# A change to a kernel

A Trainium2 kernel in raw Bass. Each change is traced through the code before it is run; then its result is given, and at the end why.

## The inputs

The reference program's inputs, by name, type and shape:

~~~text
x: float32 [12500, 64]
src: int32 [412500]
dst: int32 [412500]
edge_attr_4: float32 [412500, 4]
L0_gnn_weight: float32 [64, 64]
L1_gnn_Wm1: float32 [132, 64]
L1_gnn_bm1: float32 [64]
L1_gnn_gm1: float32 [64]
L1_gnn_betm1: float32 [64]
L1_gnn_Wm2: float32 [64, 64]
L1_gnn_bm2: float32 [64]
L1_gnn_gm2: float32 [64]
L1_gnn_betm2: float32 [64]
L1_gnn_Wu1: float32 [128, 64]
L1_gnn_bu1: float32 [64]
L1_gnn_gu1: float32 [64]
L1_gnn_betu1: float32 [64]
L1_gnn_Wu2: float32 [64, 64]
L1_gnn_bu2: float32 [64]
L1_gnn_gu2: float32 [64]
L1_gnn_betu2: float32 [64]
~~~

## The kernel

This version passes the check below. Parts that the changes do not touch are left out, as marked.

~~~python
from contextlib import ExitStack
import numpy as np
import concourse.bass as bass
from concourse import mybir
F32 = mybir.dt.float32
BF16 = mybir.dt.bfloat16
I32 = mybir.dt.int32
ALU = mybir.AluOpType
ACT = mybir.ActivationFunctionType
AX = mybir.AxisListType.X
ds = bass.ds
P = 128
N, D, E = 12500, 64, 412500
NCH = -(-N // P)
NC = NCH + 1
NFAKE = NCH * P
NROW = NC * P
COLS = 3224
LASTE = E - (P - 1) * COLS
UNIT = 31
RB = 8 * UNIT
NRB = COLS // RB
PIECE = COLS // 4
REC = 8
TB = 16
NBLK = -(-(COLS + 2 * NC) // TB)
# ... lines 27 to 40 stand in the diff
def build(nc, x, src, dst, attr, w0t, wm1, bm1, gm1, betm1, wm2, bm2, gm2, betm2,
          wu1, bu1, gu1, betu1, wu2, bu2, gu2, betu2, out):
    ctx = ExitStack()
    dram = lambda name, shape, dt: nc.dram_tensor(name, shape, dt, kind="Internal").ap()
    rec_d = dram("rec_d", ((NBLK + 2) * P * TB, REC), F32)
    ids_d = dram("ids_d", (TCOL * P,), I32)
    h0_d = dram("h0_d", (NROW, ROW), F32)
    rows_d = dram("rows_d", (NBLK + 2, P, TB * ROW), F32)
# ... lines 49 to 51 left out
    with ctx:
# ... lines 53 to 55 left out
        def sem(name):
            s = nc.alloc_semaphore(name)
            phase_sems.append(s)
            return s
# ... lines 60 to 65 left out
        HA = sb("HA", [P, NC * (D + AGW)])
        HB = HA[:, 0:NC * D]
        AG = HA[:, NC * D:NC * (D + AGW)]
# ... lines 69 to 79 left out
        top = [0]
        def take(words, dt=F32):
            a = big[:, top[0]:top[0] + words]
            top[0] += words
            assert top[0] <= BIG, top[0]
            return a if dt == F32 else a.bitcast(dt)
        ps = ctx.enter_context(nc.psum_tensor("ps", [P, 4096], F32))
        passed = {e: nc.alloc_semaphore(f"passed_{e}") for e in ("v", "a", "p", "t", "s")}
        def hold(eng, who, s, value):
            eng.wait_ge(s, value)
            eng.sem_inc(passed[who], 1)
        def chain(eng, s, loop=False):
            k = [0]
            def link(ins):
                k[0] += 1
                ins.then_inc(s, 1)
                eng.wait_ge(s, k[0])
            def done():
                eng.wait_ge(s, k[0])
                eng.sem_inc(s, -k[0])
            return (link, done) if loop else (link, k)
        def chunks_of(eng, t):
            _, c = nc.values_load_multi_w_load_instructions(
                ids[0:1, ds(t, 8)], engines=[eng.engine], min_val=0, max_val=NC - 1,
                skip_runtime_bounds_check_because="ids is clamped to NC - 1 where it is made")
            return c
        def bcast(a, n):
            return a.unsqueeze(2).to_broadcast([a.shape[0], a.shape[1], n])
        s_c, s_p, s_ld = sem("c_v"), sem("c_p"), sem("c_ld")
        with nc.Block() as block:
            @block.gpsimd
            def _(gp):
                gp.iota(iota_i[:, :], [[1, P]], base=0, channel_multiplier=0).then_inc(s_p, 1)
# ... lines 113 to 117 left out
                gp.affine_select(out=ident[:, :], in_=ident[:, :], compare_op=ALU.not_equal, fill=1.0,
                                 base=0, pattern=[[-1, P]], channel_multiplier=1).then_inc(s_p, 1)
                gp.affine_select(out=padrow[:, :], in_=padrow[:, :], compare_op=ALU.is_gt, fill=1.0,
                                 base=N, pattern=[[-P, NCH]], channel_multiplier=-1).then_inc(s_p, 1)
                for n, off in enumerate((-D, 0, D)):
                    gp.affine_select(out=fold[:, :], in_=fold[:, :], compare_op=ALU.not_equal, fill=1.0,
                                     base=off, pattern=[[-1, P]], channel_multiplier=1).then_inc(s_p, 1)
                    gp.wait_ge(s_p, 8 + n)
            @block.vector
            def _(v):
                v.memset(X[:, :, :], 0.0).then_inc(s_c, 1)
                v.memset(HB[:, :], 0.0).then_inc(s_c, 1)
                v.memset(AG[:, :], 0.0).then_inc(s_c, 1)
                v.wait_ge(s_p, 10)
                v.tensor_copy(iota_f[:, :], iota_i[:, :]).then_inc(s_c, 1)
                v.tensor_copy(iota_b[:, :], iota_i[:, :]).then_inc(s_c, 1)
                v.tensor_copy(ident_b[:, :], ident[:, :]).then_inc(s_c, 1)
            @block.sync
            def _(sp):
                sp.wait_ge(s_c, 1)
                full = (NCH - 1) * P
                sp.dma_start(X[:, 0:NCH - 1, :], x[0:full, :].rearrange("(c p) d -> p c d", p=P)).then_inc(s_ld, 16)
                sp.dma_start(X[0:N - full, NCH - 1, :], x[full:N, :]).then_inc(s_ld, 16)
                sp.wait_ge(s_ld, 32)
# ... lines 142 to 172 left out
        top[0] = 0
# ... lines 174 to 180 left out
        s_v, s_a, s_t, s_w, s_st = (sem(f"n0_{k}") for k in "vatws")
        g_in, g_tr, g_cp, g_mm, g_out = (sem(f"n0g_{k}") for k in ("in", "tr", "cp", "mm", "out"))
# ... lines 183 to 188 left out
            def _(sp):
                sp.wait_ge(s_w, 1)
                for h in range(2):
                    sp.dma_start(wblk[h * D:(h + 1) * D, h * D:(h + 1) * D], w0t).then_inc(s_st, 16)
                sp.wait_ge(s_v, 82)
                sp.dma_start(h0_d.rearrange("(c p) w -> p c w", p=P), ROWS).then_inc(s_st, 16)
                sp.wait_ge(s_st, 48)
# ... lines 196 to 282 left out
        top[0] = 0
        s_i = HB[:, 0:COLS].bitcast(I32)
        d_i = AG[:, 0:COLS].bitcast(I32)
        S = AG[:, COLS:COLS + COLS // 2].bitcast(BF16)
# ... lines 287 to 307 left out
        tgrid_i, idc_i = take(TCOL, I32), take(TCOL, I32)
# ... lines 309 to 315 left out
        s_v, s_cnt, s_cntd, s_tot, s_mm, s_pool, s_ld, s_bl, s_rk, s_clr, s_blank, s_ids, s_init = (
            sem(f"so_{k}") for k in ("v", "cnt", "cntd", "tot", "mm", "pool", "ld", "bl", "rk", "clr", "blank", "ids", "init"))
        s_r, s_p, s_q = (sem(f"so_{k}") for k in ("chain", "pos", "step"))
        att_in = [sem(f"so_att{b}") for b in range(2)]
        st_rdy = [sem(f"so_stage{b}") for b in range(2)]
        scat = [sem(f"so_scatter{b}") for b in range(2)]
        sc_free = [sem(f"so_free{b}") for b in range(2)]
        with nc.Block() as block:
            @block.sync
            def _(sp):
# ... lines 326 to 330 left out
                sp.dma_start(rec_d.rearrange("(k p t) w -> p k (t w)", p=P, t=TB),
                             blank.unsqueeze(1).to_broadcast([P, NBLK + 2, TB * REC])).then_inc(s_blank, 16)
# ... lines 333 to 337 left out
                for r in range(NRB):
                    if r >= 2:
                        sp.wait_ge(st_rdy[1], 4 * (UPR // 2) * (r - 1))
                    c0, b = r * RB, r % 2
                    n = min(RB, LASTE - c0)
                    sp.dma_start(attb[b][0:P - 1, :], attr[0:(P - 1) * COLS, :].rearrange("(p j) w -> p j w", p=P - 1)[
                        :, c0:c0 + RB, :].rearrange("p j w -> p (j w)")).then_inc(att_in[b], 16)
# ... lines 345 to 351 left out
            def _(v):
# ... lines 353 to 360 left out
                for b in range(2):
                    v.memset(rec_stage[b], 0.0).then_inc(s_clr, 1)
                v.memset(zc, 0.0).then_inc(s_clr, 1)
# ... lines 364 to 368 left out
                with v.Fori(0, NC) as c:
# ... lines 370 to 372 left out
                    v.sem_inc(s_cnt, -1)
                v.sem_inc(s_cntd, 1)
# ... lines 375 to 379 left out
                v.wait_ge(s_clr, 3)
# ... lines 381 to 386 left out
                v.wait_ge(s_pool, 3)
                v.tensor_copy(tgrid, tgrid_i).then_inc(s_tot, 1)
# ... lines 389 to 395 left out
                with v.Fori(0, NRB) as r:
                    link, done = chain(v, s_r, loop=True)
# ... lines 398 to 401 left out
                    v.sem_inc(s_p, -K3 - 1)
                    with v.Fori(0, NC // K3) as c:
# ... lines 404 to 420 left out
                        v.sem_inc(s_q, -5 * K3)
# ... lines 422 to 430 left out
                    v.sem_inc(s_rk, 1)
            @block.tensor
            def _(t):
                t.wait_ge(s_cntd, 1)
                t.wait_ge(s_pool, 2)
                t.matmul(ps[:, 0:NC], ones[:, :], cnt, start=True, stop=True).then_inc(s_mm, 1)
                t.matmul(ps[:, 512:512 + NC], tri, cnt, start=True, stop=True).then_inc(s_mm, 1)
            @block.scalar
            def _(a):
                a.wait_ge(s_clr, 2)
                a.wait_ge(s_v, 6)
                def stage_unit(r, u, b, ab):
                    hold(a, "a", sc_free[b], r * (UPR // 2) + u + 1)
                    c0 = u * (2 * UNIT) + b * UNIT
                    a.activation(ix_stage[b], s_i[:, ds(r * RB + c0, UNIT)], ACT.Copy).then_inc(st_rdy[b], 1)
                    a.activation(rec_stage3[b][:, :, 0], SL[:, ds(r * RB + c0, UNIT)], ACT.Copy).then_inc(st_rdy[b], 1)
                    a.activation(rec_stage3[b][:, :, 1], d_i[:, ds(r * RB + c0, UNIT)], ACT.Copy).then_inc(st_rdy[b], 1)
                    a.activation(rec_stage3[b][:, :, 2:6],
                                 attb[ab][:, ds(c0 * 4, UNIT * 4)].rearrange("p (j w) -> p j w", w=4),
                                 ACT.Copy).then_inc(st_rdy[b], 1)
# ... lines 451 to 460 left out
            @block.gpsimd
            def _(gp):
                gp.memset(tri, 0.0).then_inc(s_pool, 1)
# ... lines 464 to 470 stand in the diff
                def scatter(b, n):
                    hold(gp, "p", st_rdy[b], n * 4 + 4)
                    for j in range(UNIT):
                        gp.indirect_dma_start(rec_d, bass.IndirectOffsetOnAxis(ix_stage[b][:, j:j + 1], 0),
                                              rec_stage[b][:, j * REC:(j + 1) * REC], None).then_inc(scat[b], 16)
                def release(b, n):
                    hold(gp, "p", scat[b], n * (16 * UNIT) + 16 * UNIT)
                    gp.sem_inc(sc_free[b], 1)
# ... lines 479 to 499 left out
        class Pass:
            def __init__(self, name, row):
# ... lines 502 to 507 left out
                two = lambda k: [sem(f"{name}_{k}{b}") for b in range(2)]
                self.rec_in, self.idx_rdy, self.gath, self.g_free, self.stored, self.oh, self.ot_used = (
                    two(k) for k in ("rec", "idx", "gath", "gfree", "stored", "onehot", "oused"))
                self.ot_done, self.ot_cp, self.xs_done, self.xs_free = (
                    sem(f"{name}_{k}") for k in ("otdone", "otcp", "xsdone", "xsfree"))
        def load_records(sp, q, extra=()):
            for b in range(2):
                sp.dma_start(q.rec[b], rec_blk[b]).then_inc(q.rec_in[b], 16)
# ... lines 516 to 546 left out
        def turn_onehots(t, q, b, i, k):
# ... lines 548 to 554 left out
            t.sem_inc(q_used, 1)
        def copy_onehots(a, q, k):
            hold(a, "a", q.ot_done, k + 1)
            hold(a, "a", q.xs_done, k + 1)
            for n in range(2):
                last = a.activation(q.OT[:, n * 1024:(n + 1) * 1024], OTP[:, n * 1024:(n + 1) * 1024], ACT.Copy)
            last.then_inc(q.ot_cp, 1)
        def src_rows(t, q, k, table, squares=None):
# ... lines 563 to 571 stand in the diff
                                 start=(s == 0), stop=(s == 2))
                if squares is not None:
# ... lines 574 to 576 left out
        top[0] = 0
        T0 = take(NC * 3 * D // 2 + 8, BF16)[:, 0:NC * 3 * D]
        T0q = T0.rearrange("p (c q d) -> p c q d", q=3, d=D)
        T2 = take((NC * 3 + 1) // 2, BF16)[:, 0:NC * 3]
        T2q = T2.rearrange("p (c q d) -> p c q d", q=3, d=1)
        mark0 = top[0]
        R0 = take(NC * ROW).rearrange("p (c w) -> p c w", w=ROW)
        R0t = AG[:, 0:NC * D].rearrange("p (c d) -> p c d", d=D)
        q2t = take(NC).unsqueeze(2)
        s_v, s_in = sem("t0_v"), sem("t0_in")
        with nc.Block() as block:
            @block.sync
            def _(sp):
                sp.dma_start(R0, h0_d.rearrange("(c p) w -> p c w", p=P)).then_inc(s_in, 16)
                sp.wait_ge(s_in, 16)
            @block.vector
            def _(v):
                link, k = chain(v, s_v)
                v.wait_ge(s_in, 16)
                piece3(v, link, R0[:, :, 0:D], R0t, T0q)
# ... lines 597 to 606 stand in the diff
        with nc.Block() as block:
            @block.sync
            def _(sp):
                load_records(sp, q0)
            @block.gpsimd
            def _(gp):
                gathers(gp, q0, h0_d)
            @block.scalar
            def _(a):
                for b in range(2):
                    a.sem_inc(q0.stored[b], 1)
                a.sem_inc(q0.ot_cp, 1)
# ... lines 619 to 630 left out
            def _(t):
                for b in range(2):
                    t.sem_inc(q0.ot_used[b], 1)
                t.sem_inc(q0.xs_done, 1)
                with t.Fori(0, NBLK // 2) as i:
                    for b in range(2):
                        k = i * 2 + b
                        turn_onehots(t, q0, b, i, k)
                        src_rows(t, q0, k, T0, T2)
            @block.vector
            def _(v):
                for b in range(2):
                    v.sem_inc(q0.g_free[b], 1)
                v.sem_inc(q0.xs_free, 1)
                onehots(v, q0, 0, 0)
                with v.Fori(0, NBLK // 2) as i:
                    for b in range(2):
                        k = i * 2 + b
                        G3 = q0.G[b].rearrange("p (t w) -> p t w", w=ROW)
                        onehots(v, q0, 1 - b, i + b)
                        hold(v, "v", q0.gath[b], i * (16 * TB) + 16 * TB)
                        hold(v, "v", q0.xs_done, k + 2)
# ... lines 653 to 667 stand in the diff
        top[0] = mark0
        W3 = take(NT)
        ssq, pn, lp, lm, se, t1, t2, at_ = [take(1) for _ in range(8)]
        s_m, s_v, s_a, s_t = sem("w_m"), sem("w_v"), sem("w_a"), sem("w_t")
        with nc.Block() as block:
            @block.vector
            def _(v):
                link, k = chain(v, s_m)
                link(v.tensor_scalar(W1, XY, -2.0, 1.0, ALU.mult, ALU.add))
                link(v.tensor_tensor(W2, W1, Y2, ALU.add))
                link(v.tensor_tensor(W3, X2a, Y2, ALU.mult))
# ... lines 679 to 681 left out
                link(v.tensor_scalar(R2, X2a, -1.0, 1.0, ALU.mult, ALU.add))
                link(v.tensor_tensor(W1, W2, R2, ALU.mult))
                link(v.tensor_tensor(W1, W1, XY, ALU.mult))
# ... lines 685 to 702 left out
                link(v.tensor_tensor(R2, W1, VAL, ALU.mult))
# ... lines 704 to 712 left out
                link(v.tensor_tensor(t1, t1, at_, ALU.mult))
                link(v.tensor_scalar(R2, R2, t1, None, ALU.mult))
# ... lines 715 to 722 stand in the diff
                a.activation(W1, R2, ACT.Sqrt).then_inc(s_a, 1)
                a.wait_ge(s_v, 6)
                a.activation(W1, R2, ACT.Ln, bias=1.0).then_inc(s_a, 1)
                a.activation(W2, R2, ACT.Ln, bias=1.0, scale=-1.0).then_inc(s_a, 1)
                a.wait_ge(s_v, 11)
                a.activation(W2, R2, ACT.Square, accum_out=ssq).then_inc(s_a, 1)
# ... lines 729 to 734 left out
                a.activation(R2, R2, ACT.Exp, scale=-1.0).then_inc(s_a, 1)
            @block.tensor
            def _(t):
# ... lines 738 to 781 stand in the diff
                    sp.dma_start(G0[b], rows_d[ds(k, 1), :, :].rearrange("k p w -> p (k w)")).then_inc(u0.inn[b], 16)
                    sp.dma_start(u0.rec[b], rec_blk[ds(k, 1), :, :].rearrange("k p w -> p (k w)")).then_inc(u0.inn[b], 16)
                for b in range(2):
# ... lines 785 to 809 stand in the diff
            def _(t):
                for b in range(2):
                    t.sem_inc(u0.freed[b], 1)
                with t.Fori(0, NBLK // 2) as i:
                    for b in range(2):
                        hold(t, "t", u0.oh[b], i * 2 + 2)
                        hold(t, "t", u0.freed[b], i + 1)
                        for n in range(TB):
# ... lines 818 to 826 stand in the diff
        s_v, s_a = sem("m_v"), sem("m_a")
        with nc.Block() as block:
# ... lines 829 to 834 stand in the diff
                link(v.tensor_tensor(U, A3[:, :, 0:D], bcast(t1, D), ALU.mult))
                link(v.tensor_scalar(V, U, 0.0, None, ALU.min))
# ... lines 837 to 847 left out
                link(v.reciprocal(t1, un))
                link(v.tensor_tensor(sc, sc, t1, ALU.mult))
# ... lines 850 to 867 stand in the diff
        T1 = take(NC * 3 * D // 2 + 8, BF16)[:, 0:NC * 3 * D]
        mark1 = top[0]
# ... lines 870 to 875 left out
        s_w, s_wd, s_bd, g_in, g_tr, g_cp, g_mm, g_sp, g_end = (sem(f"n1_{k}") for k in
                                                        ("w", "wd", "bd", "in", "tr", "cp", "mm", "sp", "end"))
        PAB = ps[:, 1024:1024 + CPI * 2 * D].rearrange("p (c w) -> p c w", w=2 * D)
        W = CPI * D
        with nc.Block() as block:
            @block.sync
            def _(sp):
                sp.wait_ge(s_w, 3)
# ... lines 884 to 889 left out
                sp.dma_start(b_d.rearrange("(c p) d -> p c d", p=P),
                             AG[:, 0:NC * D].rearrange("p (c d) -> p c d", d=D)).then_inc(s_bd, 16)
                sp.wait_ge(s_bd, 16)
            @block.vector
            def _(v):
                v.memset(wab, 0.0).then_inc(s_w, 1)
                v.memset(AG[:, NCH * D:NC * D], 0.0).then_inc(s_w, 1)
                v.memset(T1[:, NCH * 3 * D:NC * 3 * D], 0.0).then_inc(s_w, 1)
                v.wait_ge(s_wd, 80)
                with v.Fori(0, NIT) as i:
                    v.tensor_copy(stage, HB[:, ds(i * W, W)]).then_inc(g_in, 1)
                    hold(v, "v", g_mm, i + 1)
                    link, done = chain(v, g_sp, loop=True)
# ... lines 903 to 908 left out
                v.sem_inc(g_end, 1)
            @block.scalar
            def _(a):
                with a.Fori(0, NIT) as i:
                    hold(a, "a", g_tr, i + 1)
                    a.activation(hT, ps[:, 0:W], ACT.Copy).then_inc(g_cp, 1)
# ... lines 915 to 928 left out
        top[0] = mark1
# ... lines 930 to 935 left out
        s_w, s_wd, s_sum, s_rt, s_rcp, s_bn, e_done, e_cp = (sem(f"l1_{k}") for k in
            ("w", "wd", "sum", "rt", "rcp", "bn", "edone", "ecp"))
        e_st = [sem(f"l1_est{b}") for b in range(2)]
        bn_free = [sem(f"l1_bnfree{b}") for b in range(2)]
        rec_used = [sem(f"l1_recused{b}") for b in range(2)]
        with nc.Block() as block:
            @block.sync
            def _(sp):
                sp.wait_ge(s_w, 1)
                for n in range(TB):
                    sp.dma_start(watt[n * REC + 2:n * REC + 6, (n // 2) * P + (n % 2) * D:(n // 2) * P + (n % 2) * D + D],
                                 wm1[2 * D:2 * D + 4, :]).then_inc(s_wd, 16)
                load_records(sp, q1, extra=(rec_used,))
            @block.gpsimd
            def _(gp):
                gathers(gp, q1, b_d)
            @block.scalar
            def _(a):
                for b in range(2):
                    a.sem_inc(e_st[b], 1)
                a.sem_inc(q1.ot_cp, 1)
                indices(a, q1, 0, 0)
                copy_onehots(a, q1, 0)
                def block_of(b, i, k, last=False):
# ... lines 960 to 962 left out
                    a.activation(recT, RECT, ACT.Copy).then_inc(s_rcp, 1)
# ... lines 964 to 968 left out
                    a.activation(E1[b], E1P, ACT.Copy).then_inc(e_cp, 1)
# ... lines 970 to 980 left out
            def _(t):
                for b in range(2):
                    t.sem_inc(q1.ot_used[b], 1)
                t.sem_inc(q1.xs_done, 1)
                t.wait_ge(s_wd, 16 * TB)
                def turn_records(b, k):
                    t.transpose(RECT, q1.rec[b], ident[:, :]).then_inc(s_rt, 1)
                    hold(t, "t", s_rt, k + 1)
                    t.sem_inc(rec_used[b], 1)
# ... lines 990 to 1012 left out
            def _(v):
# ... lines 1014 to 1018 left out
                def statistics(b, i, k):
# ... lines 1020 to 1024 left out
                    v.sem_inc(bn_free[b], 1)
                def add_rows(b, i, k):
# ... lines 1027 to 1030 left out
                    v.sem_inc(q1.g_free[b], 1)
                    v.sem_inc(q1.xs_free, 1)
# ... lines 1033 to 1048 left out
        def batchnorm_edges(name, gamma, beta, scale, shift, bias=None, pad_of=None):
            top[0] = mark1
            mv, sums, g, be, bi, t1, t2 = take(2), take(2), take(1), take(1), take(1), take(1), take(1)
            yp, t3 = take(2), take(1)
            s_v, s_a, s_t, s_d = (sem(f"{name}_{k}") for k in "vatd")
            with nc.Block() as block:
                @block.sync
                def _(sp):
                    n = 0
                    for t_, a_ in ((g, gamma), (be, beta)) + (((bi, bias),) if bias is not None else ()):
                        for h in range(2):
                            sp.dma_start(t_[h * D:(h + 1) * D, :], a_.rearrange("(n a) -> n a", a=1)).then_inc(s_d, 16)
                    sp.wait_ge(s_d, 96 if bias is not None else 64)
                @block.tensor
                def _(t):
                    t.wait_ge(s_v, 5)
                    t.matmul(ps[:, 0:2], fold[:, :], sums, start=True, stop=True).then_inc(s_t, 1)
                    if pad_of is not None:
                        t.matmul(ps[:, 512:513], w2blk[:, :], pad_of[:, :], start=True, stop=True).then_inc(s_t, 1)
                @block.scalar
                def _(a):
                    a.wait_ge(s_v, 15)
                    a.activation(t3, t2, ACT.Sqrt).then_inc(s_a, 1)
                    if pad_of is None:
                        a.wait_ge(s_v, 25)
                        a.activation(zpad[:, :], shift, ACT.Relu).then_inc(s_a, 1)
# ... lines 1075 to 1114 left out
        top[0] = mark1
        E1 = [take(TB * D) for _ in range(2)]
        Z = [take(TB * D) for _ in range(2)]
        s_w, s_wd, s_bn = sem("y_w"), sem("y_wd"), sem("y_bn")
        y_in, y_z, y_mm, y_free = ([sem(f"y_{k}{b}") for b in range(2)] for k in ("in", "z", "mm", "free"))
        def load_e1(sp, b, k, s):
            sp.dma_start(E1[b], e1_d[ds(k, 1), :, :].rearrange("k p w -> p (k w)")).then_inc(s, 16)
        with nc.Block() as block:
            @block.sync
            def _(sp):
                sp.wait_ge(s_w, 1)
                for h in range(2):
                    sp.dma_start(w2blk[h * D:(h + 1) * D, h * D:(h + 1) * D], wm2).then_inc(s_wd, 16)
                for b in range(2):
                    load_e1(sp, b, b, y_in[b])
                with sp.Fori(0, NBLK // 2 - 1) as i:
                    for b in range(2):
                        hold(sp, "s", y_z[b], i + 1)
                        load_e1(sp, b, i * 2 + (2 + b), y_in[b])
            @block.scalar
            def _(a):
                for b in range(2):
                    a.sem_inc(y_mm[b], 1)
                with a.Fori(0, NBLK // 2) as i:
                    for b in range(2):
                        hold(a, "a", y_in[b], i * 16 + 16)
                        hold(a, "a", y_mm[b], i + 1)
                        a.activation(Z[b], E1[b], ACT.Relu, bias=shift1[:, :], scale=scale1[:, :]).then_inc(y_z[b], 1)
            @block.tensor
            def _(t):
                t.wait_ge(s_wd, 32)
                with t.Fori(0, NBLK // 2) as i:
                    for b in range(2):
                        hold(t, "t", y_z[b], i + 1)
                        hold(t, "t", y_free[b], i + 1)
                        for h in range(2):
                            m = t.matmul(ps[:, b * 1024 + h * 512:b * 1024 + (h + 1) * 512], w2blk[:, :],
                                         Z[b][:, h * 512:(h + 1) * 512], start=True, stop=True)
                        m.then_inc(y_mm[b], 1)
            @block.vector
            def _(v):
                v.memset(w2blk[:, :], 0.0).then_inc(s_w, 1)
                for b in range(2):
                    v.sem_inc(y_free[b], 1)
                with v.Fori(0, NBLK // 2) as i:
                    for b in range(2):
# ... lines 1161 to 1164 left out
                        last.then_inc(s_bn, 1)
                        hold(v, "v", s_bn, i * 2 + (b + 1))
                        v.sem_inc(y_free[b], 1)
# ... lines 1168 to 1173 stand in the diff
        s_f, s_tmp = take(P), take(P)
# ... lines 1175 to 1187 stand in the diff
                t.wait_ge(s_v, 2)
                t.matmul(ps[:, 0:P], ones[:, :], t2m, start=True, stop=True)
                t.matmul(ps[:, 512:512 + P], ones[:, :], w2s, start=True, stop=True).then_inc(s_t, 1)
            @block.vector
            def _(v):
                link, k = chain(v, s_v)
                link(v.tensor_scalar(t2m, ident[:, :], scale2[:, :], None, ALU.mult))
                link(v.tensor_scalar(w2s, ident[:, :], shift2[:, :], None, ALU.mult))
                v.wait_ge(s_t, 1)
                link(v.tensor_tensor(w2s, w2blk[:, :], ps[:, 0:P], ALU.mult))
                link(v.memset(ones_b, 1.0))
# ... lines 1199 to 1201 left out
                for q in range(1, 3):
                    link(v.tensor_scalar(s_tmp, s3[:, 0, q, :], ident[:, q:q + 1], None, ALU.mult))
                    link(v.tensor_tensor(s_row, s_row, s_tmp, ALU.add))
# ... lines 1205 to 1210 stand in the diff
            for n in tiles:
                last = eng.tensor_scalar(u1.O[b][:, n * P:(n + 1) * P], iota_f[:, :],
                                         u1.rec[b][:, n * REC:n * REC + 1], None, ALU.is_equal)
            last.then_inc(u1.oh[b], 1)
        with nc.Block() as block:
            @block.gpsimd
            def _(gp):
# ... lines 1218 to 1224 stand in the diff
                with gp.Fori(1, NBLK // 2) as i:
                    for b in range(2):
                        plain(b, i)
            @block.sync
            def _(sp):
                def load(b, k):
                    load_e1(sp, b, k, u1.inn[b])
                    sp.dma_start(u1.rec[b], rec_blk[ds(k, 1), :, :].rearrange("k p w -> p (k w)")).then_inc(u1.inn[b], 16)
                for b in range(2):
                    load(b, b)
                with sp.Fori(0, NBLK // 2 - 1) as i:
                    for b in range(2):
                        hold(sp, "s", u1.oh[b], i * 2 + 2)
                        hold(sp, "s", v_z[b], i + 1)
                        load(b, i * 2 + (2 + b))
            @block.scalar
# ... lines 1241 to 1277 stand in the diff
                    hold(t, "t", u1_msg[b], i + 1)
# ... lines 1279 to 1297 stand in the diff
            def _(v):
# ... lines 1299 to 1305 stand in the diff
                add_sums(v, u1, 0, 0, 0, D, D, AGS[0])
                with v.Fori(1, NBLK // 2) as i:
                    plain(0, i)
                    add_sums(v, u1, 1, i - 1, i * 2 - 1, D, D, AGS[1])
                    plain(1, i)
# ... lines 1311 to 1317 stand in the diff
        stage3 = stage.rearrange("p (c w) -> p c w", w=P)
        uT = take(CPI * P)
        wu1p, wu2p = take(P), take(P)
# ... lines 1321 to 1324 left out
        s_w, s_wd, s_cp, s_bn, s_v, s_a, s_o, s_out = (sem(f"f_{k}") for k in ("w", "wd", "cp", "bn", "v", "a", "o", "out"))
        f_in, f_tr, f_u, f_mm, f_y = (sem(f"f1_{k}") for k in ("in", "tr", "u", "mm", "y"))
# ... lines 1327 to 1340 left out
        with nc.Block() as block:
            @block.sync
            def _(sp):
                sp.wait_ge(s_w, 3)
                sp.dma_start(wu1p[:, 0:D], wu1).then_inc(s_wd, 16)
                sp.dma_start(wu2p[0:D, 0:D], wu2).then_inc(s_wd, 16)
                for n, a_ in enumerate((bu1, bu2, gu1, gu2, betu1, betu2)):
                    sp.dma_start(colp[0:D, n:n + 1], a_.rearrange("(n a) -> n a", a=1)).then_inc(s_wd, 16)
                sp.wait_ge(s_wd, 128)
            @block.vector
# ... lines 1351 to 1356 stand in the diff
                    v.tensor_copy(stage3[:, :, D:P], AG[:, ds(i * WD, WD)].rearrange("p (c d) -> p c d", d=D)
                                  ).then_inc(f_in, 1)
                    hold(v, "v", f_tr, i + 1)
                v.wait_ge(f_y, NIT)
                link, k = chain(v, s_v)
# ... lines 1362 to 1376 left out
            def _(a):
                a.wait_ge(s_wd, 128)
                with a.Fori(0, NIT) as i:
                    hold(a, "a", f_tr, i + 1)
                    a.activation(uT, ps[:, 0:W], ACT.Copy).then_inc(f_u, 1)
                    hold(a, "a", f_mm, i + 1)
                    a.activation(Y1[:, ds(i * W, W)], ps[:, 2048:2048 + W], ACT.Identity, bias=colp[:, 0:1]).then_inc(f_y, 1)
                a.wait_ge(s_v, 3)
                a.activation(t3, t1, ACT.Sqrt).then_inc(s_a, 1)
        f_z, f_mm, f_y = (sem(f"f2_{k}") for k in ("z", "mm", "y"))
        s_v, s_a = sem("f2_v"), sem("f2_a")
        with nc.Block() as block:
            @block.scalar
            def _(a):
                with a.Fori(0, NIT) as i:
                    a.activation(stage, Y1[:, ds(i * W, W)], ACT.Relu, bias=sh1, scale=sc1).then_inc(f_z, 1)
                    hold(a, "a", f_mm, i + 1)
                    a.activation(Y2[:, ds(i * W, W)], ps[:, 0:W], ACT.Identity, bias=colp[:, 1:2]).then_inc(f_y, 1)
                a.wait_ge(s_v, 3)
                a.activation(t3, t1, ACT.Sqrt).then_inc(s_a, 1)
            @block.tensor
            def _(t):
                with t.Fori(0, NIT) as i:
                    hold(t, "t", f_z, i + 1)
                    for o in range(0, W, 512):
                        n = min(512, W - o)
                        m = t.matmul(ps[:, o:o + n], wu2p, stage[:, o:o + n], start=True, stop=True)
                    m.then_inc(f_mm, 1)
                    hold(t, "t", f_y, i + 1)
            @block.vector
            def _(v):
                v.wait_ge(f_y, NIT)
                link, k = chain(v, s_v)
                node_stats(v, link, Y2, mv2, colp[:, 3:4], colp[:, 5:6], sc2, sh2, s_a, 1)
        f_z, f_tr, f_add = (sem(f"f3_{k}") for k in ("z", "tr", "add"))
        with nc.Block() as block:
            @block.scalar
            def _(a):
                with a.Fori(0, NIT) as i:
                    a.activation(stage, Y2[:, ds(i * W, W)], ACT.Relu, bias=sh2, scale=sc2).then_inc(f_z, 1)
                    hold(a, "a", f_add, i + 1)
            @block.tensor
            def _(t):
                with t.Fori(0, NIT) as i:
                    hold(t, "t", f_z, i + 1)
                    for c in range(CPI):
                        m = t.transpose(ps[:, c * P:(c + 1) * P], stage[:, c * P:(c + 1) * P], ident[:, :])
                    m.then_inc(f_tr, 1)
            @block.vector
            def _(v):
                XF = X[:, :, :].rearrange("p c d -> p (c d)")
                with v.Fori(0, NIT) as i:
                    hold(v, "v", f_tr, i + 1)
                    o = XF[:, ds(i * WD, WD)].rearrange("p (c d) -> p c d", d=D)
                    v.tensor_tensor(o, o, ps[:, 0:W].rearrange("p (c w) -> p c w", w=P)[:, :, 0:D], ALU.add
                                    ).then_inc(f_add, 1)
            @block.sync
            def _(sp):
                sp.wait_ge(f_add, NIT)
                full = (NCH - 1) * P
                sp.dma_start(out[0:full, :].rearrange("(c p) d -> p c d", p=P), X[:, 0:NCH - 1, :]).then_inc(s_out, 16)
                sp.dma_start(out[full:N, :], X[0:N - full, NCH - 1, :]).then_inc(s_out, 16)
                sp.wait_ge(s_out, 32)
# ... lines 1440 to 1461 left out
~~~

## The check

Each version is built for the chip and then run in the instruction-level simulator with its race detector on. The run must end, and the outputs must be finite and agree with the reference within bounds. A version can fail by a data race, a semaphore race, a deadlock, NaN or inf, wrong values, a read of memory that it has not written, or a refusal by the build. The simulator fills memory that was never written with NaN and refuses most reads of bytes that still belong to an earlier tile.

## Change 1, to the kernel above

~~~diff
--- before.py
+++ after.py
@@ -27,14 +27,15 @@
 NBLK += NBLK % 2
 NT = NBLK * TB
 SLOTS = NT * P
-TCOL = -(-NT // P)
+NPR = NT // 2
+TCOL = -(-NPR // P)
 ROW = 68
 INVLAM, SQ, LAM, REAL = D, D + 1, D + 2, D + 3
 NIT = 7
 CPI = NCH // NIT
 AGW = D + 1
 EPS = 1e-5
-BIG = 26500
+BIG = 28900
 CLIP = float(np.float32(1.0 - 1e-7))
 MAXNORM = 1.0 - 0.004
 assert COLS == NRB * RB and NCH == NIT * CPI
@@ -464,7 +465,7 @@
                 gp.wait_ge(s_pool, 1)
                 gp.affine_select(out=tri, in_=tri, compare_op=ALU.is_ge, fill=1.0,
                                  base=0, pattern=[[-1, P]], channel_multiplier=1).then_inc(s_pool, 1)
-                gp.iota(tgrid_i, [[1, TCOL]], base=0, channel_multiplier=TCOL).then_inc(s_pool, 1)
+                gp.iota(tgrid_i, [[2, TCOL]], base=0, channel_multiplier=2 * TCOL).then_inc(s_pool, 1)
                 for b in range(2):
                     gp.sem_inc(sc_free[b], 1)
                 gp.wait_ge(s_blank, 16)
@@ -563,9 +564,9 @@
             hold(t, "t", q.ot_cp, k + 2)
             hold(t, "t", q.xs_free, k + 1)
             for n in range(TB):
-                if n % 8 == 0:
-                    chunks = chunks_of(t, k * TB + n)
-                c = chunks[n % 8]
+                if n == 0:
+                    chunks = chunks_of(t, k * (TB // 2))
+                c = chunks[n // 2]
                 lhsT = q.OT[:, n * P:(n + 1) * P]
                 for s in range(3):
                     m = t.matmul(XSF[:, n * D:(n + 1) * D], lhsT, table[:, ds(c * (3 * D) + s * D, D)],
@@ -597,10 +598,10 @@
                 piece3(v, link, R0[:, :, SQ:SQ + 1], q2t, T2q)
         end_phase()
         top[0] = mark0
-        XY, X2a, VAL = [take(NT) for _ in range(3)]
+        XY, X2a, VAL, LAMA = [take(NT) for _ in range(4)]
         mark0 = top[0]
         q0 = Pass("l0", ROW)
-        prod = take(TB * D)
+        prod = HB[:, NT:NT + TB * D]
         pr = prod.rearrange("p (t d) -> p t d", d=D)
         R2, Y2 = HB[:, 0:NT], AG[:, 0:NT]
         s_e = sem("l0_e")
@@ -653,15 +654,16 @@
                         v.tensor_tensor(pr, XS, G3[:, :, 0:D], ALU.mult).then_inc(s_e, 1)
                         v.tensor_copy(VAL[:, ds(k * TB, TB)], G3[:, :, REAL]).then_inc(s_e, 1)
                         v.tensor_copy(Y2[:, ds(k * TB, TB)], G3[:, :, SQ]).then_inc(s_e, 1)
-                        v.wait_ge(s_e, 3)
+                        v.tensor_copy(LAMA[:, ds(k * TB, TB)], G3[:, :, LAM]).then_inc(s_e, 1)
+                        v.wait_ge(s_e, 4)
                         v.sem_inc(q0.g_free[b], 1)
                         v.tensor_reduce(X2a[:, ds(k * TB, TB)], X2.rearrange("p (t q) -> p t q", q=3), AX, ALU.add
                                         ).then_inc(s_e, 1)
                         v.tensor_reduce(XY[:, ds(k * TB, TB)], pr, AX, ALU.add).then_inc(s_e, 1)
-                        v.wait_ge(s_e, 4)
+                        v.wait_ge(s_e, 5)
                         v.sem_inc(q0.xs_free, 1)
-                        v.wait_ge(s_e, 5)
-                        v.sem_inc(s_e, -5)
+                        v.wait_ge(s_e, 6)
+                        v.sem_inc(s_e, -6)
         end_phase()
         top[0] = 0
         W1, W2 = take(NT), take(NT)
@@ -715,8 +717,9 @@
                 link(v.tensor_scalar(W1, R2, 0.2, None, ALU.mult))
                 link(v.tensor_tensor(R2, R2, W1, ALU.max))
                 assert k[0] == 38
+                link(v.memset(AG, 0.0))
                 v.wait_ge(s_a, 8)
-                link(v.memset(AG, 0.0))
+                link(v.tensor_tensor(R2, R2, LAMA, ALU.mult))
             @block.scalar
             def _(a):
                 a.wait_ge(s_v, 1)
@@ -738,44 +741,58 @@
                 t.wait_ge(s_a, 4)
                 t.matmul(ps[:, 0:1], ones[:, :], ssq, start=True, stop=True).then_inc(s_t, 1)
         class Sums:
-            def __init__(self, name):
+            def __init__(self, name, width):
+                self.AG2 = take(NC * width)
                 self.rec = [take(TB * REC) for _ in range(2)]
                 self.O = [take(TB * P) for _ in range(2)]
                 two = lambda k: [sem(f"{name}_{k}{b}") for b in range(2)]
                 self.inn, self.oh, self.mm, self.freed = (two(k) for k in ("in", "oh", "mm", "free"))
                 self.add = sem(f"{name}_add")
         def add_sums(v, q, b, i, k, width, stride, base):
-            hold(v, "v", q.mm[b], i + 1)
-            link, done = chain(v, q.add, loop=True)
+            chunks = chunks_of(v, k * (TB // 2))
             for n in range(TB // 2):
-                if n % 4 == 0:
-                    chunks = chunks_of(v, k * TB + 2 * n)
-                o = AG[:, ds(chunks[2 * n % 8] * width, width)]
-                link(v.tensor_tensor(o, o, ps[:, base + n * stride:base + n * stride + width], ALU.add))
-            done()
+                if n % (TB // 4) == 0:
+                    hold(v, "v", q.mm[b], i * 2 + (1 + n // (TB // 4)))
+                if n >= 2:
+                    v.wait_ge(q.add, n - 1)
+                o = (q.AG2 if n % 2 else AG)[:, ds(chunks[n] * width, width)]
+                c0 = base + n // (TB // 4) * 512 + n % (TB // 4) * stride
+                v.tensor_tensor(o, o, ps[:, c0:c0 + width], ALU.add).then_inc(q.add, 1)
+            v.wait_ge(q.add, TB // 2)
+            v.sem_inc(q.add, -(TB // 2))
             v.sem_inc(q.freed[b], 1)
         end_phase()
         top[0] = 0
-        u0 = Sums("u0")
+        u0 = Sums("u0", AGW)
         G0 = [take(TB * ROW) for _ in range(2)]
+        s_clr = sem("u0_clr")
         wl = [take(TB) for _ in range(2)]
-        s_wl = sem("u0_wl")
+        w_in = [sem(f"u0_w{b}") for b in range(2)]
         POOL0 = 5
         def weighted_onehots(eng, b, tiles):
             for n in tiles:
                 last = eng.tensor_scalar(u0.O[b][:, n * P:(n + 1) * P], iota_f[:, :],
-                                         u0.rec[b][:, n * REC:n * REC + 1], wl[b][:, n:n + 1],
-                                         ALU.is_equal, ALU.mult)
+                                         u0.rec[b][:, n * REC:n * REC + 1], wl[b][:, n:n + 1], ALU.is_equal, ALU.mult)
             last.then_inc(u0.oh[b], 1)
         with nc.Block() as block:
             @block.gpsimd
             def _(gp):
-                def weighted(b, i, k):
-                    hold(gp, "p", s_wl, k + 1)
-                    weighted_onehots(gp, b, range(POOL0))
                 with gp.Fori(0, NBLK // 2) as i:
                     for b in range(2):
-                        weighted(b, i, i * 2 + b)
+                        hold(gp, "p", u0.inn[b], i * 32 + 32)
+                        hold(gp, "p", w_in[b], i + 1)
+                        weighted_onehots(gp, b, range(POOL0))
+            @block.scalar
+            def _(a):
+                def weights(b, i, k):
+                    if not isinstance(i, int):
+                        hold(a, "a", u0.mm[b], i * 2)
+                    a.activation(wl[b], R2[:, ds(k * TB, TB)], ACT.Copy).then_inc(w_in[b], 1)
+                weights(0, 0, 0)
+                weights(1, 0, 1)
+                with a.Fori(1, NBLK // 2) as i:
+                    for b in range(2):
+                        weights(b, i, i * 2 + b)
             @block.sync
             def _(sp):
                 def load(b, k):
@@ -785,25 +802,23 @@
                     load(b, b)
                 with sp.Fori(0, NBLK // 2 - 1) as i:
                     for b in range(2):
-                        hold(sp, "s", u0.mm[b], i + 1)
+                        hold(sp, "s", u0.mm[b], i * 2 + 2)
                         load(b, i * 2 + (2 + b))
             @block.vector
             def _(v):
-                def weighted(b, i, k):
+                def weighted(b, i):
                     hold(v, "v", u0.inn[b], i * 32 + 32)
-                    if not isinstance(i, int):
-                        hold(v, "v", u0.mm[b], i)
-                    v.tensor_tensor(wl[b], R2[:, ds(k * TB, TB)], G0[b].rearrange("p (t w) -> p t w", w=ROW)[:, :, LAM],
-                                    ALU.mult).then_inc(s_wl, 1)
-                    hold(v, "v", s_wl, k + 1)
+                    hold(v, "v", w_in[b], i + 1)
                     weighted_onehots(v, b, range(POOL0, TB))
-                weighted(0, 0, 0)
-                weighted(1, 0, 1)
+                v.memset(u0.AG2, 0.0).then_inc(s_clr, 1)
+                v.wait_ge(s_clr, 1)
+                weighted(0, 0)
+                weighted(1, 0)
                 add_sums(v, u0, 0, 0, 0, AGW, P, 0)
                 with v.Fori(1, NBLK // 2) as i:
-                    weighted(0, i, i * 2)
+                    weighted(0, i)
                     add_sums(v, u0, 1, i - 1, i * 2 - 1, AGW, P, 2048)
-                    weighted(1, i, i * 2 + 1)
+                    weighted(1, i)
                     add_sums(v, u0, 0, i, i * 2, AGW, P, 0)
                 add_sums(v, u0, 1, NBLK // 2 - 1, NBLK - 1, AGW, P, 2048)
             @block.tensor
@@ -818,9 +833,10 @@
                             o = b * 2048 + n // 2 * P
                             m = t.matmul(ps[:, o:o + AGW], u0.O[b][:, n * P:(n + 1) * P],
                                          G0[b][:, n * ROW:n * ROW + AGW], start=(n % 2 == 0), stop=(n % 2 == 1))
-                        m.then_inc(u0.mm[b], 1)
+                            if n % (TB // 2) == TB // 2 - 1:
+                                m.then_inc(u0.mm[b], 1)
         end_phase()
-        top[0] = 0
+        top[0] = NC * AGW
         U = take(NCH * D).rearrange("p (c d) -> p c d", d=D)
         V = take(NCH * D).rearrange("p (c d) -> p c d", d=D)
         un, sc, t1, mean, var, rt = [take(NCH) for _ in range(6)]
@@ -829,6 +845,7 @@
             @block.vector
             def _(v):
                 link, k = chain(v, s_v)
+                link(v.tensor_tensor(AG, AG, u0.AG2, ALU.add))
                 A3 = AG[:, 0:NCH * AGW].rearrange("p (c d) -> p c d", d=AGW)
                 link(v.tensor_tensor(t1, A3[:, :, D], padrow[:, :], ALU.add))
                 link(v.reciprocal(t1, t1))
@@ -850,18 +867,18 @@
                 link(v.tensor_tensor(U, U, bcast(sc, D), ALU.mult))
                 link(v.tensor_tensor(X[:, :, :], X[:, :, :], U, ALU.add))
                 layernorm(v, link, mean, var, V)
-                assert k[0] == 25
+                assert k[0] == 26
                 v.wait_ge(s_a, 4)
                 layernorm_end(v, link, var, rt, t1)
             @block.scalar
             def _(a):
-                a.wait_ge(s_v, 4)
+                a.wait_ge(s_v, 5)
                 a.activation(V, V, ACT.Exp).then_inc(s_a, 1)
-                a.wait_ge(s_v, 9)
+                a.wait_ge(s_v, 10)
                 a.activation(rt, un, ACT.Sqrt).then_inc(s_a, 1)
-                a.wait_ge(s_v, 14)
+                a.wait_ge(s_v, 15)
                 a.activation(sc, un, ACT.Tanh).then_inc(s_a, 1)
-                a.wait_ge(s_v, 25)
+                a.wait_ge(s_v, 26)
                 a.activation(rt, var, ACT.Sqrt).then_inc(s_a, 1)
         end_phase()
         top[0] = 0
@@ -1168,6 +1185,7 @@
         batchnorm_edges("bn2", gm2, betm2, scale2[:, :], shift2[:, :], bias=bm2, pad_of=zpad)
         end_phase()
         top[0] = 0
+        u1 = Sums("u1", D)
         w2s = take(P)
         srow = take(512 // 2, BF16)
         s3 = take(3 * P // 2, BF16).rearrange("p (c q d) -> p c q d", c=1, q=3)
@@ -1175,13 +1193,12 @@
         s_row = take(P)
         ones_b = take(P // 2, BF16)
         t2m = take(P)
-        u1 = Sums("u1")
         E1 = [take(TB * D) for _ in range(2)]
         Z = [take(TB * D) for _ in range(2)]
         MSG = [take(TB * D) for _ in range(2)]
         s_v, s_t = sem("v_v"), sem("v_t")
-        v_z, v_y, v_msg, u1_msg = ([sem(f"v_{k}{b}") for b in range(2)] for k in ("z", "y", "msgfree", "msg"))
-        YP = ps[:, 0:1024]
+        v_z, v_y, u1_msg = ([sem(f"v_{k}{b}") for b in range(2)] for k in ("z", "y", "msg"))
+        YP = [ps[:, b * 1024:(b + 1) * 1024] for b in range(2)]
         with nc.Block() as block:
             @block.tensor
             def _(t):
@@ -1205,6 +1222,7 @@
                 for n in range(4):
                     link(v.tensor_copy(srow[:, n * P:(n + 1) * P], s_row))
                 link(v.memset(AG, 0.0))
+                link(v.memset(u1.AG2, 0.0))
         AGS = [2048, 3072]
         POOL1 = 5
         def plain_onehots(eng, b, tiles):
@@ -1218,7 +1236,7 @@
                 def plain(b, i):
                     hold(gp, "p", u1.inn[b], i * 32 + 32)
                     if not isinstance(i, int):
-                        hold(gp, "p", u1.mm[b], i)
+                        hold(gp, "p", u1.mm[b], i * 2)
                     plain_onehots(gp, b, range(POOL1))
                 plain(0, 0)
                 plain(1, 0)
@@ -1241,37 +1259,41 @@
             def _(a):
                 def relu1(b, i):
                     hold(a, "a", u1.inn[b], i * 32 + 32)
-                    if not isinstance(i, int):
+                    if not isinstance(i, int) or i:
                         hold(a, "a", v_y[b], i)
                     a.activation(Z[b], E1[b], ACT.Relu, bias=shift1[:, :], scale=scale1[:, :]).then_inc(v_z[b], 1)
                 def relu2(b, i):
                     hold(a, "a", v_y[b], i + 1)
-                    hold(a, "a", v_msg[b], i + 1)
-                    a.activation(MSG[b], YP, ACT.Relu).then_inc(u1_msg[b], 1)
+                    if not isinstance(i, int) or i:
+                        hold(a, "a", u1.mm[b], i * 2)
+                    a.activation(MSG[b], YP[b], ACT.Relu).then_inc(u1_msg[b], 1)
                 relu1(0, 0)
                 relu1(1, 0)
                 relu2(0, 0)
-                with a.Fori(1, NBLK // 2) as i:
-                    relu1(0, i)
-                    relu2(1, i - 1)
+                relu1(0, 1)
+                relu2(1, 0)
+                with a.Fori(1, NBLK // 2 - 1) as i:
                     relu1(1, i)
                     relu2(0, i)
+                    relu1(0, i + 1)
+                    relu2(1, i)
+                relu1(1, NBLK // 2 - 1)
+                relu2(0, NBLK // 2 - 1)
                 relu2(1, NBLK // 2 - 1)
             @block.tensor
             def _(t):
                 for b in range(2):
-                    t.sem_inc(v_msg[b], 1)
                     t.sem_inc(u1.freed[b], 1)
-                def product(b, i, k):
+                def product(b, i, first=False):
                     hold(t, "t", v_z[b], i + 1)
-                    if not isinstance(k, int) or k:
-                        hold(t, "t", u1_msg[1 - b], i + b)
+                    if not first:
+                        hold(t, "t", u1_msg[b], i)
                     for h in range(2):
-                        t.matmul(YP[:, h * 512:(h + 1) * 512], ones_b[0:3, :], srow[0:3, :], start=True, stop=False,
+                        t.matmul(YP[b][:, h * 512:(h + 1) * 512], ones_b[0:3, :], srow[0:3, :], start=True, stop=False,
                                  skip_group_check=True)
                         for p in range(4):
                             o = h * 512 + p * P
-                            m = t.matmul(YP[:, o:o + P], Z[b][:, o:o + P], w2s, start=False, stop=True,
+                            m = t.matmul(YP[b][:, o:o + P], Z[b][:, o:o + P], w2s, start=False, stop=True,
                                          skip_group_check=True)
                     m.then_inc(v_y[b], 1)
                 def sums(b, i):
@@ -1279,19 +1301,22 @@
                     hold(t, "t", u1.oh[b], i * 2 + 2)
                     hold(t, "t", u1.freed[b], i + 1)
                     for n in range(TB):
-                        o = AGS[b] + n // 2 * D
+                        o = AGS[b] + n // (TB // 2) * 512 + n // 2 % (TB // 4) * D
                         m = t.matmul(ps[:, o:o + D], u1.O[b][:, n * P:(n + 1) * P],
                                      MSG[b][:, n * D:(n + 1) * D], start=(n % 2 == 0), stop=(n % 2 == 1))
-                    m.then_inc(u1.mm[b], 1)
-                    hold(t, "t", u1.mm[b], i + 1)
-                    t.sem_inc(v_msg[b], 1)
-                product(0, 0, 0)
-                with t.Fori(0, NBLK // 2 - 1) as i:
-                    product(1, i, 1)
+                        if n % (TB // 2) == TB // 2 - 1:
+                            m.then_inc(u1.mm[b], 1)
+                product(0, 0, first=True)
+                product(1, 0, first=True)
+                sums(0, 0)
+                product(0, 1)
+                sums(1, 0)
+                with t.Fori(1, NBLK // 2 - 1) as i:
+                    product(1, i)
                     sums(0, i)
-                    product(0, i + 1, 2)
+                    product(0, i + 1)
                     sums(1, i)
-                product(1, NBLK // 2 - 1, 1)
+                product(1, NBLK // 2 - 1)
                 sums(0, NBLK // 2 - 1)
                 sums(1, NBLK // 2 - 1)
             @block.vector
@@ -1299,7 +1324,7 @@
                 def plain(b, i):
                     hold(v, "v", u1.inn[b], i * 32 + 32)
                     if not isinstance(i, int):
-                        hold(v, "v", u1.mm[b], i)
+                        hold(v, "v", u1.mm[b], i * 2)
                     plain_onehots(v, b, range(POOL1, TB))
                 plain(0, 0)
                 plain(1, 0)
@@ -1311,7 +1336,7 @@
                     add_sums(v, u1, 0, i, i * 2, D, D, AGS[0])
                 add_sums(v, u1, 1, NBLK // 2 - 1, NBLK - 1, D, D, AGS[1])
         end_phase()
-        top[0] = 0
+        top[0] = NC * D
         Y1 = take(NCH * P)
         Y2 = HA[:, 0:NCH * P]
         stage = take(CPI * P)
@@ -1351,6 +1376,8 @@
             def _(v):
                 for z in (wu1p, wu2p, colp):
                     v.memset(z, 0.0).then_inc(s_w, 1)
+                v.tensor_tensor(AG[:, 0:NC * D], AG[:, 0:NC * D], u1.AG2, ALU.add).then_inc(s_w, 1)
+                v.wait_ge(s_w, 4)
                 with v.Fori(0, NIT) as i:
                     v.tensor_copy(stage3[:, :, 0:D], HB[:, ds(i * WD, WD)].rearrange("p (c d) -> p c d", d=D)
                                   ).then_inc(f_in, 1)
~~~

### Trace

1. The diff, in order.
 - Header: NPR is new and TCOL is now made from it (ids now count tile pairs), and BIG goes from 26500 to 28900.
 - `iota`: step 2, multiplier 2*TCOL.
 - `src_rows`: one `chunks_of` per block, `chunks[n // 2]`.
 - l0: new LAMA buffer; `prod` moves into HB.
 - l0 vector loop: one more copy; `s_e` counts become 4, 5, 6.
 - W phase: memset of AG moves before `wait_ge(s_a, 8)`; R2 is multiplied by LAMA.
 - Sums: second accumulator AG2, two `mm` increments per block, `add` waits two behind.
 - u0: `wl` is made by ScalarE, with `w_in` and `s_clr`; `s_wl` is removed.
 - U phase: AG += AG2, scalar waits shifted by one, top at NC*AGW.
 - u1: AG2, YP doubled, `v_msg` removed, scalar and tensor order changed.
 - f phase: top at NC*D, AG += AG2 before the loop.

2. Sizes. NCH=98, NC=99, NBLK=214, NT=3424, NPR=1712, TCOL=14. `ids_d` holds 1792 words. The last `chunks_of` is at 213*8=1704 and reads up to 1712, inside. The iota gives 28p+2j = 2(14p+j), the first tile of pair 14p+j. Do both tiles of a pair share a chunk? Old `add_sums` put a pair into one PSUM group under `chunks[2 * n % 8]`, so the kernel's data layout already depends on it. The lines that make and load `ids` are left out.

3. Space. T0 takes 9512 words and T2 149, so mark0=9661; four arrays of 3424 end at 23357, leaving 5543 for Pass. Before, 19933 + Pass + 1024 had to fit 26500, so Pass is at most 5543: it fits exactly by the bound. In W, W3 ends at 26781, plus 8. W1 and W2 end at 6848, below XY. SBUF: HA 12771, X 6272, big 28900 words are 191772 bytes; with about 7 KiB for ids and some 4 KiB of visible constants that is near 203000 of about 212992 bytes usable. No overflow shows.

4. `prod = HB[:, NT:NT + TB * D]` covers 3424..4448 of 6336. Does it hit live data or the HB pad? R2 is 0..3424, the pad starts at 6272, and Y2 lies in AG. The order phase's `s_i` is dead by then. It closes on the printed users.

5. l0 counts. pr, VAL, Y2, LAMA make 4; `wait_ge(s_e, 4)` precedes `g_free`, so G is read in full. The X2a reduce makes 5 and `wait_ge(s_e, 5)` precedes `xs_free`; XY makes 6 and -6 resets. The Trainium skill's TensorE page calls the VectorE queue strict FIFO, so counts map to operations. LAMA copies column LAM of the same gathered rows that were reloaded from `rows_d` into G0.

6. W phase. The memset of AG now overlaps ScalarE's last Exp. The printed ScalarE operands are W1, W2, R2 and ssq, none in AG; Y2's printed readers are linked vector operations. Lines 729-734 are left out. The multiply `R2, R2, LAMA` follows `wait_ge(s_a, 8)`, so the Exp has landed. The extra link only raises a counter past earlier thresholds.

7. `add_sums`, u0. PE marks `mm` at n=7 and n=15; pair offsets 0..384 fill one bank, 512..896 the next. The vector's c0 for n=5 is base+512+128=base+640, as `n // 2 * P` gives. It waits 2i+1, then 2i+2: trip 0 waits 1, 2; i=53 waits 107, 108; i=106 waits 213, 214. PE writes the second bank while VectorE reads the first: different banks, so no collision.
 Could two adds to one chunk overlap? Operation n waits `add` at n-1, the count after operation n-2, the previous one in that buffer; n-1 is in the other. n=2 waits 1, n=7 waits 6; all 8 are awaited before -8 and `freed`. One operand is PSUM, one SBUF, so the two-SBUF-input hang does not apply.

8. u0 weights. Removing the vector's `mm` hold raises the question of who protects O[b] and wl[b]. ScalarE holds `mm[b]` at 2i before writing wl; both writers of O hold `w_in[b]` at i+1, so matmuls of trip i-1 are done. Those matmuls needed `oh` at 2i, so the old wl was read. First trips: `weights(0, 0, 0)` and `(1, 0, 1)` give `w_in`=1 each. At i=53, Pool and VectorE wait 54, ScalarE waits 106. SP reloads rec and G0 after `mm` 2i+2; G0 is now read by PE alone, which reaches its load through `oh`. AG2 is cleared and awaited on `s_clr`. R2 remains in HB. Deadlock: ScalarE for (0,i) has earlier passed `mm[1]` at 2(i-1), whose matmuls need onehots and frees of earlier trips only. It closes.

9. U phase. AG2 is words 0..6435 and `top[0] = NC * AGW` starts U at 6435, so it survives. Links: AG add 1, t1 add 2, reciprocal 3, U 4, V 5; ScalarE waits 5. The rest shift by one and the assert is 26. Both operands are [P, 6435].

10. u1 PSUM and ordering. YP uses banks 0-1 and 2-3, AGS 4-5 and 6-7. `sums` writes n//8*512 + (n//2%4)*64, matching c0.
 - Z[b]: `relu1(b, i)` waits `v_y` i, after product(b,i-1).
 - YP[b]: product(b,i) waits `u1_msg` i, after ScalarE's read.
 - MSG[b]: `relu2(b, i)` waits `mm` 2i, after both halves of sums(b,i-1). That replaces `v_msg`.
 - O[b]: both writers wait `mm` 2i.
 relu1(0,1) has integer i=1, and `or i` makes it hold. relu2(0,0) and (1,0) skip properly.

11. u1 deadlock by hand. PE: product(0,0), product(1,0), sums(0,0) needs relu2(0,0), third on ScalarE. product(0,1) needs relu1(0,1), which needs the second load; SP needs `oh[0]` 2 and `v_z[0]` 1, both early. sums(1,0) needs relu2(1,0), next on ScalarE. Trip 1: product(1,1) needs relu1(1,1), next; sums(0,1) needs relu2(0,1), `oh[0]` 4 and `freed[0]` 2; VectorE gave add_sums(0,0), then plain(0,1). product(0,2) needs relu1(0,2), whose load needs `oh[0]` 4, already demanded. sums(1,1) needs add_sums(1,0), which needs sums(1,0). Last: loop trip 105 does product(0,106); the tail does product(1,106), sums(0,106), sums(1,106), with matching relus. No cycle.
 Counter overtaking: the next `oh`, `v_z` and `inn` rises need SP's load or PE's `v_y` or `mm`, which follow the earlier waits. It closes.

12. u1.AG2 sits first at 0..6336 and is cleared by a link in the preparatory block, with AG. In f, `top[0] = NC * D` starts Y1 beyond it. The add raises `s_w` to 4 and `wait_ge(s_w, 4)` precedes staging; SP's wait for 3 still means three FIFO memsets. Printed f buffers reach 6336+12544+1792+1792+256=22720, leaving 6180; lines 1321-1324 are left out and their total cannot be formed.

13. Weighing. No fault follows from printed lines. The riskiest new access is the unlinked alternating add into AG and AG2; `if n >= 2: v.wait_ge(q.add, n - 1)` closes it. Remaining doubt lies in unseen allocations and the unseen ids load. The forecast is a pass.

Verdict before the run: it passes the check (chance of passing: 86 in 100).

### Result

The version passed the check.

## Why change 1 passed

A near version failed with a data race:

~~~text
PsumBankConflict: PSUM bank conflict (core 0): DVE READ(ps) and the earlier PE WRITE(ps) both use PSUM bank 4, partitions 0-31, and nothing orders them: the earlier instruction is PE instruction #38546 and engine DVE is only synchronized with PE instructions through #38538.
Prior Instruction I-6056 :  PE Matmult out=[dt.float32@ps_set+2496:[[4096, 128], [1, 64]]] in=[dt.float32@big_set+16896:[[28900, 128], [1, 64]], dt.float32@big_set+8512:[[28900, 128], [1, 128]]] start_tensor_calc=False stop_tensor_calc=True tile_size=(128, 128) tile_position=(0, 0)  update:S[u1_mm0]++1
[cut]
~~~

From that version to this one:

~~~diff
--- before.py
+++ after.py
@@ -757,5 +757,6 @@
                     v.wait_ge(q.add, n - 1)
                 o = (q.AG2 if n % 2 else AG)[:, ds(chunks[n] * width, width)]
-                v.tensor_tensor(o, o, ps[:, base + n * stride:base + n * stride + width], ALU.add).then_inc(q.add, 1)
+                c0 = base + n // (TB // 4) * 512 + n % (TB // 4) * stride
+                v.tensor_tensor(o, o, ps[:, c0:c0 + width], ALU.add).then_inc(q.add, 1)
             v.wait_ge(q.add, TB // 2)
             v.sem_inc(q.add, -(TB // 2))
@@ -1301,5 +1302,5 @@
                     hold(t, "t", u1.freed[b], i + 1)
                     for n in range(TB):
-                        o = AGS[b] + n // 2 * D
+                        o = AGS[b] + n // (TB // 2) * 512 + n // 2 % (TB // 4) * D
                         m = t.matmul(ps[:, o:o + D], u1.O[b][:, n * P:(n + 1) * P],
                                      MSG[b][:, n * D:(n + 1) * D], start=(n % 2 == 0), stop=(n % 2 == 1))
~~~

The easiest place to break was the half-block handover in u1. PE now increments `u1.mm` at tiles 7 and 15, and after the first increment `add_sums` reads pairs 0 to 3 while PE still writes pairs 4 to 7. By the Trainium skill's PSUM page, two engines must not use one bank and quadrant at once, even at different addresses.

`o = AGS[b] + n // (TB // 2) * 512 + n // 2 % (TB // 4) * D` keeps the halves apart: for b=0, pairs 0 to 3 start at 2048 (bank 4) and pairs 4 to 7 at 2560 (bank 5). `c0` reads the same places.

The near version used `AGS[b] + n // 2 * D`, so all eight 64-word pairs filled words 2048 to 2559, bank 4 alone. Its message names a write at 2496 = 2048 + 7*64 with stop set and `S[u1_mm0]++`: tile 15. DVE was synchronized through #38538, eight PE instructions before #38546, which fits tile 7. The reading add is not named; likely one of pairs 0 to 3.

u0 was safe either way: its stride of 128 already puts pair 4 at 512. In the kernel before the change, the single increment after tile 15 protected the shared bank.

The trace in hindsight. The forecast was right. Step 7 decided it for u0 ("different banks, so no collision"). Step 10 carried it to u1 by listing AGS banks 4-5 and 6-7 and matching `sums` to `c0`, though it did not repeat the collision argument there. Step 13 ranked the alternating add as riskiest; the near run failed at the bank split instead, which the trace had covered. The recounted totals agree: 5543 words for Pass, 213 and 214 on the last trip, and 6180 words left in f after the printed buffers. Step 2 (ids), step 6 (lines 729-734) and step 12 (1321-1324) rested partly on left-out lines; the pass settles these for the check, not for the chip.

To carry over. When a change signals a PSUM consumer part-way through a block, check for each stride used that the part being read and the part still being written lie in different banks, and that writer and reader compute the same offsets.
